# A change to a kernel

A Trainium2 kernel in raw Bass. Each change is traced through the code before it is run; then its result is given, and at the end why.

## The kernel

This version passes the check below. Parts that the changes do not touch are left out, as marked.

~~~python
from contextlib import ExitStack
import concourse.bass as bass
from concourse import mybir
ALU = mybir.AluOpType
ACT = mybir.ActivationFunctionType
AX = mybir.AxisListType
F32 = mybir.dt.float32
F32R = mybir.dt.float32r
BF16 = mybir.dt.bfloat16
P = 128
EPS = 1e-5
PAIRS = ((0, 0), (0, 1), (1, 0))
# ... lines 13 to 33 left out
def keyvals(nc, sem, x, ctx, wk, wv, wq, ident, stage, xf, pair_raw, q_landed, k_dram, v_dram):
# ... lines 35 to 46 left out
    assert odd in (32, 64, 96) and rest and full % 2 == 0 and (NX // P) % 2 == 0
# ... lines 48 to 67 left out
    def sent(tile, G):
        return 16 * sum(len(rows_of(2 * g + tile // 2)) for g in range(G))
# ... lines 70 to 79 left out
    def pieces(G):
        return sum(len(xf_pieces(t)) for t in range(2 * G))
# ... lines 82 to 95 left out
    with ExitStack() as mem:
        def sb(n, shape, dt=F32):
            return mem.enter_context(nc.sbuf_tensor("kv_" + n, shape, dt))
# ... lines 99 to 287 left out
        def _(dve):
# ... lines 289 to 324 left out
            def add(to, b, part):
                dve.tensor_tensor(to, bank[:, b, :], part, ALU.add).then_inc(by_dve, 1)
# ... lines 327 to 341 left out
            def sum_b(n):
# ... lines 343 to 346 left out
                elif n == 1:
# ... lines 348 to 350 left out
                elif n == 2:
# ... lines 352 to 404 left out
def queries(nc, sem, x, wq, ident, stage, xf, pair_raw, base, first_landed, q_dram, k_dram, k_landed, scale):
    batches, rows, hidden = x.shape
    _, d, heads, _ = q_dram.shape
# ... lines 408 to 412 left out
    NS = batches // (2 * per)
# ... lines 414 to 416 left out
    ends = [s * apart + apart - 1 for s in range(NS)]
    tiles = [(s, j, i * rows, rows, x[2 * per * s + per * j + i])
             for s in range(1, NS) for j in range(2) for i in range(per)]
# ... lines 420 to 435 left out
    with ExitStack() as mem:
        def sb(n, shape, dt=F32):
            return mem.enter_context(nc.sbuf_tensor("pr_" + n, shape, dt))
# ... lines 439 to 561 left out
        def _(act):
# ... lines 563 to 570 left out
            def high_x(s, i):
                if i in (1, 3, 4, 5):
                    wait_t(act, s, {1: 1, 3: 0, 4: 2, 5: 3}[i])
                elif s:
                    act.wait_ge(xf_full, of_set[s][len(of_set[s]) // 2 - 1 if i == 0 else -1] + 1)
                if s:
                    act.wait_ge(prod, 7 * ends[s - 1] + i + 1)
# ... lines 578 to 597 left out
            for G in range(NG):
                s = work[G][0]
                for i in range(7):
# ... lines 601 to 618 left out
                    if G == ends[s] and s + 1 < NS:
# ... lines 620 to 623 left out
        def _(dve):
# ... lines 625 to 661 left out
            def add(to, b, part):
                dve.scalar_tensor_tensor(out=to[:, :], in0=bank[:, b, :width], scalar=scale, in1=part[:, :],
                                         op0=ALU.mult, op1=ALU.add).then_inc(by_dve, 1)
            def sum_w(G, n):
# ... lines 666 to 669 left out
                elif n == 1:
                    dve.wait_ge(s_made, 4 * G + 1)
                    last = dve.tensor_tensor(sf[:, 1], sf[:, 0], r[:, 0, :half, :], ALU.subtract)
                elif n == 2:
# ... lines 674 to 678 left out
            def sum_x(s, n):
# ... lines 680 to 683 left out
                elif n == 1:
                    wait_t(dve, s, 0)
                    dve.tensor_tensor(tf[:, 1], xf[:, half:, 1, :], tf[:, 0], ALU.subtract).then_inc(t_made, 1)
                elif n == 2:
# ... lines 688 to 706 left out
            for G in range(NG):
                s = work[G][0]
                for i in range(7):
# ... lines 710 to 737 left out
                    if s + 1 < NS:
                        if G == ends[s] - 1 and i in (2, 3, 5):
                            sum_x(s + 1, (2, 3, 5).index(i))
                        if G == ends[s]:
# ... lines 742 to 749 left out
def attend(nc, sem, q_dram, k_dram, v_dram, o_dram, ident, k_raw, k_landed, o_free, ahead):
# ... lines 751 to 766 left out
    spans = ((0, split), (split, cols))
    assert left * groups == P and NC * P <= 512
# ... lines 769 to 796 left out
    with ExitStack() as mem:
        def sb(n, shape, dt=F32):
            return mem.enter_context(nc.sbuf_tensor(n, shape, dt))
# ... lines 800 to 823 left out
        def tail_blocks(b, part):
            return tail[b % 2][:, part, :].rearrange("p (g c) -> p g c", g=groups)[:, :, :left]
        def pt_of(I, part):
            _, G, t = place(I)
            if t is None:
                return pt_tail[:, part, :, :]
            if t < TG // 2:
                return pt_first[:, part, :, t * P:(t + 1) * P]
            return pt_second[G % 2][:, part, :, (t - TG // 2) * P:(t - TG // 2 + 1) * P]
        @block.sync
        def _(sp):
# ... lines 835 to 861 left out
            for b in range(batches):
                more = b + 1 < batches
                if more:
# ... lines 865 to 877 left out
        def _(pool):
# ... lines 879 to 882 left out
            pool.sem_inc(o_free[0], 16)
            pool.sem_inc(o_free[1], 16)
            def split_q(G, part, h):
                at = slice(h * split, (h + 1) * split)
                if part == 0 and h == 0:
# ... lines 888 to 890 left out
                if part == 0:
# ... lines 892 to 920 left out
            for part in range(2):
                for h in range(2):
                    split_q(0, part, h)
            for k in range(NC):
                low_v(0, k)
            for I in range(N + LAG + 1):
                if I < N:
# ... lines 928 to 931 left out
                    if t is not None and t < 3 and G + 1 < NGR:
                        for part, h in (((0, 0), (0, 1)), ((1, 0),), ((1, 1),))[t]:
                            split_q(G + 1, part, h)
# ... lines 935 to 942 left out
        def _(pe):
            def turn_k(b, g):
# ... lines 945 to 949 left out
                elif g == 3:
# ... lines 951 to 979 left out
            def weigh(G, h, s):
                b, g = divmod(G, groups)
                lo, hi = spans[h]
# ... lines 983 to 1100 left out
def second_norm_and_gates(nc, sem, source, stats, keep, x1s, x1t, ident, rank, inter, c1_raw, c2_raw, landed, c1t, c2s,
# ... lines 1102 to 1104 left out
    tiles = [(a, min(P, tokens - a)) for a in range(0, tokens, P)]
# ... lines 1106 to 1113 left out
    S = len(keep)
# ... lines 1115 to 1121 left out
    with ExitStack() as mem:
        def sb(n, shape, dt=F32):
            return mem.enter_context(nc.sbuf_tensor("mid_" + n, shape, dt))
# ... lines 1125 to 1133 left out
        def columns(g):
            return tiles[zg[g][0]][0], sum(tiles[zg[g][1] - 1])
        @block.sync
        def _(sp):
            for t, (a, n) in enumerate(tiles):
                if t < len(keep):
                    continue
# ... lines 1141 to 1157 left out
        def _(dve):
            def low_part(t):
                a, n = tiles[t]
                dve.wait_ge(high, t + 1)
                dve.tensor_tensor(x1_at(1, a, a + n), turned_ps[t % B][:, :, :n],
                                  x1_at(0, a, a + n).bitcast(F32), ALU.subtract).then_inc(low, 1)
            def low_gate(r):
# ... lines 1165 to 1169 left out
                elif r < rounds:
# ... lines 1171 to 1202 left out
            for t in range(NT):
                low_part(t)
# ... lines 1205 to 1209 left out
        def _(act):
            def high_gate(r):
# ... lines 1212 to 1215 left out
                elif r < rounds:
# ... lines 1217 to 1226 left out
            def high_part(t):
                a, n = tiles[t]
                act.wait_ge(turned, t + 1)
                act.activation(x1_at(0, a, a + n), turned_ps[t % B][:, :, :n], ACT.Copy).then_inc(high, 1)
# ... lines 1231 to 1243 left out
            for t in range(NT):
                high_part(t)
# ... lines 1246 to 1252 left out
        def _(pe):
# ... lines 1254 to 1256 left out
            def turn(t):
                a, n = tiles[t]
                if t % 2 == 0:
                    pe.wait_ge(ready_act, t // 2 + 1)
                else:
                    pe.wait_ge(ready_pool, t // 2 + 1)
                if t >= B:
                    pe.wait_ge(low, t - B + 1)
                elif t == 0:
                    pe.wait_ge(g_done, rounds - 1)
                for c in range(chunks):
                    last = pe.transpose(turned_ps[t % B][:, c, :n], raw[t][:n, c * P:(c + 1) * P], ident[:n, :n])
                last.then_inc(turned, 1)
            def factors(g):
                lo, hi = columns(g)
                gate_bank(rounds + g)
                pe.wait_ge(low, zg[g][1])
                for c in range(chunks):
                    for b in range(2):
                        last = pe.matmul(banks[:, bank_of[rounds + g], :hi - lo], c1t[:, c, :], x1_at(b, lo, hi)[:, c, :],
                                         start=(c == 0 and b == 0), stop=(c == chunks - 1 and b == 1))
                last.then_inc(g_full, 1)
            pe.wait_ge(landed, 32 * len(starts))
            for r in range(rounds):
                gate_bank(r)
                for k in range(per):
                    at = banks[:, bank_of[r], k * P:(k + 1) * P]
                    if r < 2:
                        last = pe.transpose(at, c1_raw[:, (4 * r + k) * P:(4 * r + k + 1) * P], ident[:, :])
                    else:
                        last = pe.transpose(at, c2_raw[:, per * (r - 2) + k, :], ident[:, :])
                last.then_inc(g_full, 1)
            for t in range(NT):
                turn(t)
                for g in range(NZ):
                    if t == min(zg[g][1] + 1, NT - 1) and g < NZ - 1:
                        factors(g)
            factors(NZ - 1)
class SparseTiles:
    R_HIDDEN, R_DOWN, SUMS = 5, 5, 1
    def __init__(self, sem, S, groups, per, idx, keep, value, totals, w1, w2t):
        self.S, self.groups, self.tokens = S, groups, S * P
        self.idx, self.keep, self.value, self.totals, self.w1, self.w2t = idx, keep, value, totals, w1, w2t
        self.gathered = [sem(f"row_gathered{i}") for i in range(max(self.R_HIDDEN, self.R_DOWN))]
        self.done, self.clipped = sem("row_done"), sem("value_clipped")
        dots = [("in", n % S, n // S) for n in range(S * groups)]
        sums = [("out", n % S, n // S) for n in range(S * groups)]
        bodies = groups // per - 1
        self.hidden, self.body = [], [range(0)]
        for b in range(bodies):
            first = len(self.hidden)
            mine = dots[len(dots) * b // bodies:len(dots) * (b + 1) // bodies]
            assert mine[-1][2] // per <= b + 1
            self.hidden += mine
            if b:
                self.hidden += sums[self.SUMS * (b - 1):self.SUMS * b]
            self.body.append(range(first, len(self.hidden)))
        self.down = sums[self.SUMS * (bodies - 1):]
    def earlier(self, steps, k):
        return max([j for j in range(k) if steps[j][:2] == steps[k][:2]], default=None)
    def gather(self, pool, kind, s, g, row):
        return pool.indirect_dma_start(row[:, :], None, (self.w1 if kind == "in" else self.w2t)[:, :],
                                       bass.IndirectOffsetOnAxis(self.idx[:, s, g:g + 1], 0))
    def column(self, s, g):
        return self.value[:, g * self.S + s:g * self.S + s + 1]
    def dot(self, dve, s, g, row):
        return dve.tensor_tensor_reduce(row[:, :], row[:, :], self.keep[s][:, :], 1.0, 0.0, ALU.mult, ALU.add,
                                        self.column(s, g))
    def clip(self, dve, steps):
        at = self.value[:, steps[0][2] * self.S + steps[0][1]:steps[-1][2] * self.S + steps[-1][1] + 1]
        return dve.tensor_scalar(at, at, 0.0, None, ALU.max)
    def axpy(self, dve, s, g, row, total):
        return dve.scalar_tensor_tensor(out=total[:, :], in0=row[:, :], scalar=self.column(s, g), in1=total[:, :],
                                        op0=ALU.mult, op1=ALU.add)
def hidden_layer(nc, sem, w1, x1t, c2s, zs, h_dram, ident, closed, sparsity, stored, sparse, residual, raw, landed, spare,
                 ahead):
    inter, hidden = w1.shape
    chunks, blocks = hidden // P, inter // P
    pairs = blocks // 2
    skip = sparse.tokens
    tokens = x1t.shape[3]
    tiles = 4
    width = tokens // tiles
# ... lines 1340 to 1350 stand in the diff
        at, n = k * P - skip, P if k < tt - 1 else tail
        for t in range(tiles):
            lo, hi = max(at, t * width), min(at + n, (t + 1) * width)
            if lo < hi:
                parts[t].append((k, n, lo - at, hi - at, lo - t * width, hi - t * width))
    turned = sem("w1_turned")
    high, low = sem("w1_high"), sem("w1_low")
    gated, topped, compared = sem("gated"), sem("topped"), sem("compared")
    masked, step = sem("masked"), sem("mask_step")
    summed, h_out, made = sem("h_summed"), sem("h_out"), sem("keys_made")
    waited = sem("gate_waited")
    slots = sparse.R_HIDDEN
    gathered = sparse.gathered
    base_made, idx_made, dotted, clipped = sem("base_made"), sem("idx_made"), sparse.done, sparse.clipped
    totals_in = sem("totals_in")
    with ExitStack() as mem:
        def sb(n, shape, dt=F32):
            return mem.enter_context(nc.sbuf_tensor("hid_" + n, shape, dt))
        w = [sb(f"w{i}", [P, 2, chunks, P], F32R) for i in range(2)]
        top = sb("top", [P, tt * per])
        lead = [sb(f"lead{x}", [P, pair, g], BF16) for x, g in enumerate(spans)]
        keys = sb("keys", [P, sparsity])
        key_bf = sb("key_bf", [P, sparsity, most], BF16)
        equal = [sb(f"equal{x}", [P, pair, sparsity, g], BF16) for x, g in enumerate(spans)]
        mask = [[sb(f"mask{i}_{x}", [P, pair, sparsity, g], BF16) for x, g in enumerate(spans)] for i in range(2)]
        half = sb("half", [P, pair, sparsity // 2, most], BF16)
        quarter = sb("quarter", [P, pair, sparsity // 4, most], BF16)
        h = [spare[1][:, i * tokens:(i + 1) * tokens] for i in range(2)]
        base = keys[:, :sparse.groups]
        ring = [spare[2][1], spare[0], spare[1][:, 2 * tokens:2 * tokens + hidden], sb("ring3", [P, hidden]), spare[2][0]]
        lent = [max(k for k in range(len(sparse.hidden)) if k % slots == i) for i in (0, 4)]
        gate = mem.enter_context(nc.psum_tensor("gate", [P, 2, 512], F32))
        turn = mem.enter_context(nc.psum_tensor("turn", [P, 2, 512], F32))
        acc = mem.enter_context(nc.psum_tensor("hid_acc", [P, tiles, 512], F32))
        block = mem.enter_context(nc.Block())
        w1_v = w1.rearrange("(j p) n -> j p n", p=P)
        def over_pairs(eng, body):
            body(0, 0, True, True)
            with eng.Fori(0, pairs // 2 - 1) as k:
                body(2 * k + 1, 1, True, False)
                body(2 * k + 2, 0, True, False)
            body(pairs - 1, 1, False, False)
        @block.sync
        def _(sp):
            def load(j, p):
                sp.dma_start(raw[p][:, :], w1_v[bass.ds(j, 1)].rearrange("a p n -> (a p) n")).then_inc(landed[p], 16)
            def store(j, p):
                sp.wait_ge(h_out, tiles * (j + 2))
                sp.dma_start(h_dram[bass.ds(j, 1)].rearrange("a p n -> (a p) n"), h[p][:, :]).then_inc(stored[p], 16)
            for s in range(sparse.S):
                sp.dma_start(sparse.totals[s][:, :], residual[s * P:(s + 1) * P, :]).then_inc(totals_in, 16)
            with sp.Fori(0, pairs - 1) as i:
                for p in range(2):
                    sp.wait_ge(turned, 2 * (2 * i + p + 1))
                    load(2 * i + p + 2, p)
                    store(2 * i + p, p)
            sp.wait_ge(turned, 2 * (blocks - 1))
            ahead.load_weights(sp, 0)
            sp.wait_ge(turned, 2 * blocks)
            ahead.load_weights(sp, 1)
            store(blocks - 2, 0)
            sp.wait_ge(dotted, max(lent) + 1)
            for p in range(2):
                sp.wait_ge(stored[p], 16 * (blocks // 4))
            ahead.load_left(sp, 0)
            ahead.load_left(sp, 1)
            store(blocks - 1, 1)
        @block.gpsimd
        def _(pool):
            pool.iota(keys[:, :], [[-1, sparsity]], base=sparsity, channel_multiplier=0,
                      allow_small_or_imprecise_dtypes=True).then_inc(made, 1)
            pool.wait_ge(made, 1)
            pool.tensor_scalar(key_bf[:, :, :], keys[:, :].rearrange("q (c a) -> q c a", a=1).to_broadcast(
                [P, sparsity, most]), 1.0 / P, None, ALU.mult).then_inc(made, 1)
            pool.wait_ge(made, 2)
            pool.iota(base, [[sparsity, sparse.groups]], base=sparsity, channel_multiplier=0,
                      allow_small_or_imprecise_dtypes=True).then_inc(base_made, 1)
            pool.sem_inc(stored[0], 16)
# ... lines 1429 to 1435 stand in the diff
                if k >= slots:
                    pool.wait_ge(dotted, k - slots + 1)
                sparse.gather(pool, kind, s, g, ring[k % slots]).then_inc(gathered[k % slots], 16)
        @block.tensor
        def _(pe):
            def turn_w(i, p, s):
                if s == 0:
                    pe.wait_ge(landed[p], 16 * (i + 1))
                for c in range(4):
# ... lines 1445 to 1456 stand in the diff
            def close(m, p, t):
                for x, (k, n, a, b, lo, hi) in enumerate(parts[t]):
                    x_half, at = divmod(2 * k + p, spans[0])
                    last = pe.matmul(acc[:, t, lo:hi], mask[m][x_half][:n, :, :, at].rearrange("q a b -> q (a b)"),
                                     closed[:n, a:b], start=False, stop=(x == len(parts[t]) - 1))
                last.then_inc(summed, 1)
            def sums(j, p, t):
                pe.wait_ge(h_out, tiles * j + t + 1)
                for c in range(chunks):
                    for a, b in PAIRS:
                        pe.matmul(acc[:, t, :width], w[p][:, a, c, :],
                                  x1t[:, b, c, t * width:(t + 1) * width],
                                  start=(c == 0 and (a, b) == PAIRS[0]), stop=False)
            def body(i, m, more, first):
                for p in range(2):
                    j = 2 * i + p
                    another = more or p == 0
                    early = first and p == 0
# ... lines 1475 to 1512 stand in the diff
        @block.scalar
        def _(act):
            def high_part(j, p, s):
                act.wait_ge(turned, 2 * j + s + 1)
                act.activation(w[p][:, 0, 4 * s:4 * s + 4, :], turn[:, s, :].rearrange("q (c n) -> q c n", c=4),
                               ACT.Copy).then_inc(high, 1)
            def evacuate(i, p, t):
                j = 2 * i + p
                act.wait_ge(summed, tiles * (j + 1) + t + 1)
# ... lines 1522 to 1534 stand in the diff
                last.then_inc(compared, 1)
            def body(i, m, more, first):
                for p in range(2):
                    j = 2 * i + p
                    another = more or p == 0
# ... lines 1540 to 1572 stand in the diff
        @block.vector
        def _(dve):
            def low_part(j, p, s):
# ... lines 1576 to 1589 stand in the diff
                n, g = sparsity // 2, spans[x]
                dve.wait_ge(step, 4 * (2 * i + x) + 1)
                dve.tensor_tensor(half[:, :, :, :g], equal[x][:, :, :n, :], equal[x][:, :, n:, :], ALU.max).then_inc(step, 1)
            def quartered(i, x):
                n, g = sparsity // 4, spans[x]
                dve.wait_ge(step, 4 * (2 * i + x) + 2)
                dve.tensor_tensor(quarter[:, :, :, :g], half[:, :, :n, :g], half[:, :, n:, :g], ALU.max).then_inc(step, 1)
            def leading(i, x):
                dve.wait_ge(step, 4 * (2 * i + x) + 3)
                dve.tensor_reduce(lead[x][:, :, :], quarter[:, :, :, :spans[x]].rearrange("q b c a -> q b a c"), AX.X,
                                  ALU.max).then_inc(step, 1)
            def mark(i, m, x):
                dve.wait_ge(step, 4 * (2 * i + x) + 4)
                dve.tensor_tensor(mask[m][x][:, :, :, :], equal[x][:, :, :, :],
                                  lead[x][:, :, :].rearrange("q b (c a) -> q b c a", c=1).to_broadcast(
                                      [P, pair, sparsity, spans[x]]),
                                  ALU.not_equal).then_inc(masked, 1)
            def indices(i):
                at = slice(i * per, (i + 1) * per)
                for s in range(sparse.S):
                    last = dve.scalar_tensor_tensor(
                        out=sparse.idx[:, s, at].rearrange("q (b a) -> q b a", b=2),
                        in0=lead[0][:, :, 2 * s:2 * s + 2].rearrange("q a b -> q b a"), scalar=-1.0 * P,
                        in1=base[:, at].rearrange("q (b a) -> q b a", b=2), op0=ALU.mult, op1=ALU.add)
                last.then_inc(idx_made, 1)
            def sparse_step(k):
                kind, s, g = sparse.hidden[k]
                dve.wait_ge(gathered[k % slots], 16 * (k // slots + 1))
                if kind == "in":
                    sparse.dot(dve, s, g, ring[k % slots]).then_inc(dotted, 1)
                else:
                    before = sparse.earlier(sparse.hidden, k)
                    if before is None:
                        dve.wait_ge(totals_in, 16 * sparse.S)
                    else:
                        dve.wait_ge(dotted, before + 1)
                    sparse.axpy(dve, s, g, ring[k % slots], sparse.totals[s]).then_inc(dotted, 1)
            def clip(i):
                mine = [k for k in sparse.body[i] if sparse.hidden[k][0] == "in"]
                dve.wait_ge(dotted, mine[-1] + 1)
                sparse.clip(dve, [sparse.hidden[k] for k in mine]).then_inc(clipped, 1)
            def steps(some):
                for k in some:
                    sparse_step(k)
            def tree(i, m, x, between):
                keyed(i, x)
                steps(between[:1])
                halved(i, x)
                quartered(i, x)
                steps(between[1:2])
                leading(i, x)
                steps(between[2:3])
                mark(i, m, x)
# ... lines 1643 to 1688 stand in the diff
            low_part(0, 0, 0)
            low_part(0, 0, 1)
            first_pair()
            for i in range(1, pairs):
                body(i, i % 2, i + 1 < pairs)
def project_out(nc, sem, name, left, first_stored, left_stored, weights, residual, out, w_raw, l_raw, w_landed,
                l_landed, stored, beside, stats, ahead):
    chunks, _, tokens = left.shape
    cols = 512
    halves = weights.shape[1] // cols
    per = 4
    quads = chunks // per
    whole = tokens // P
    tail = tokens - whole * P
    tiles = whole + 1
    r_landed = [sem(f"{name}_r_landed{i}") for i in range(2)]
    w_high, w_low = sem(name + "_w_high"), sem(name + "_w_low")
    l_high, l_low = sem(name + "_l_high"), sem(name + "_l_low")
    used, added = sem(name + "_used"), sem(name + "_added")
    waited, waited_pool = sem(name + "_waited"), sem(name + "_waited_pool")
    waited_dve = sem(name + "_waited_dve")
    assert whole % 2 == 0 and halves * tiles % 2 == 0
    with ExitStack() as mem:
        def sb(n, shape, dt=F32):
            return mem.enter_context(nc.sbuf_tensor(f"{name}_{n}", shape, dt))
        y = [sb(f"y{i}", [P, cols]) for i in range(2)]
        w = sb("w", [P, 2, chunks, cols], F32R)
        l = [sb(f"l{i}", [P, 2, per, P], F32R) for i in range(2)]
        res = [sb(f"res{i}", [P, cols]) for i in range(2)]
        acc = [mem.enter_context(nc.psum_tensor(f"{name}_acc{i}", [P, cols], F32)) for i in range(2)]
        block = mem.enter_context(nc.Block())
        left_v = left.rearrange("(q k) d t -> q d k t", k=per)
        w_v = weights.rearrange("(q k p) n -> q p k n", k=per, p=P)
        def over_half(eng, h, pair, body):
            base = h * tiles
            pair(base)
            with eng.Fori(0, (whole - 2) // 2) as i:
                for s in (2, 3):
                    body(2 * i + s, i + (base + s) // 2, (base + s) % 2, P)
            body(whole, (base + whole) // 2, (base + whole) % 2, tail)
        def at_tile(tt, h, rows):
            return bass.ds(tt * P, rows), slice(h * cols, (h + 1) * cols)
        @block.sync
        def _(sp):
            def load_left(tt, n, u, m, rows):
                j = n[1] * quads + u
                sp.wait_ge(l_low, 2 * quads * n[0] + j + 1)
                sp.sem_inc(waited, 1)
                sp.dma_start(l_raw[j % 2][:, :, :rows],
                             left_v[m][:, :, bass.ds(tt * P, rows)]).then_inc(l_landed[j % 2], 16)
            def load_residual(tt, h, i, p, rows):
                sp.wait_ge(added, 2 * i + p + 1)
                sp.sem_inc(waited, 1)
                sp.dma_start(res[p][:rows, :], residual[at_tile(tt, h, rows)]).then_inc(r_landed[p], 16)
            for h in range(halves):
                def pair(base):
                    for m in range(quads):
                        g = h * quads + m
                        if g == 0:
                            for before, count in first_stored:
                                sp.wait_ge(before, count)
                        if g >= 2:
                            sp.wait_ge(w_low, g + 1)
                            sp.dma_start(w_raw[g % 2][:, :, :],
                                         w_v[m, :, :, h * cols:(h + 1) * cols]).then_inc(w_landed[g % 2], 16)
                        if g >= 1:
                            load_left(0, divmod(base, 2), 2 * m, m, P)
                            load_left(1, divmod(base, 2), 2 * m + 1, m, P)
                        if m == quads // 2:
                            for t in range(2):
                                load_residual(t, h, (base + t) // 2, (base + t) % 2, P)
                    if h == 0:
                        for before, count in left_stored:
                            sp.wait_ge(before, count)
                def body(tt, i, p, rows):
                    for m in range(quads):
                        load_left(tt, (i, p), m, m, rows)
                        if m == quads // 2:
                            load_residual(tt, h, i, p, rows)
                over_half(sp, h, pair, body)
            ahead(sp)
        @block.gpsimd
        def _(pool):
            pool.sem_inc(w_low, 2)
            pool.sem_inc(l_low, 2)
            pool.sem_inc(used, 2)
            pool.sem_inc(added, 2)
            for h in range(halves):
                def body(tt, i, p, rows):
                    pool.wait_ge(added, 2 * i + p + 1 + 2)
                    pool.sem_inc(waited_pool, 1)
                    pool.dma_start(out[at_tile(tt, h, rows)], y[p][:rows, :]).then_inc(stored[p], 16)
# ... lines 1781 to 1787 left out
        def _(act):
# ... lines 1789 to 1793 left out
            for h in range(halves):
# ... lines 1795 to 1805 left out
                def body(tt, i, p, rows):
# ... lines 1807 to 1810 left out
        def _(dve):
# ... lines 1812 to 1816 left out
            def add(tt, h, i, p, rows, units):
                dve.wait_ge(used, 2 + units)
                dve.wait_ge(r_landed[p], 16 * (i + 1))
                if not isinstance(i, int) or i > 0:
                    dve.wait_ge(stored[p], 16 * i)
                dve.tensor_tensor(y[p][:rows, :], acc[p][:rows, :], res[p][:rows, :], ALU.add).then_inc(added, 1)
                if stats is not None:
                    dve.wait_ge(added, 2 * i + p + 1 + 2)
                    dve.sem_inc(waited_dve, 1)
                    dve.bn_stats(stats[:rows, tt, h, :] if isinstance(tt, int)
                                 else stats[:rows, bass.ds(tt, 1), h, :].rearrange("p a n -> p (a n)"),
                                 y[p][:rows, :])
            for h in range(halves):
# ... lines 1830 to 1842 left out
                def body(tt, i, p, rows):
                    for m in range(quads):
                        low_left((i, p), m, rows)
                        if m == 1:
                            add(tt - 1, h, i + p - 1, 1 - p, P, (2 * i + p) * quads)
# ... lines 1848 to 1851 left out
        def _(pe):
# ... lines 1853 to 1861 left out
            for h in range(halves):
# ... lines 1863 to 1869 left out
                def body(tt, i, p, rows):
# ... lines 1871 to 1885 left out
def project_down(nc, sem, left, left_stored, weights, residual, out, sparse, ahead):
    chunks, _, tokens = left.shape
# ... lines 1888 to 1892 left out
    tiles = whole + 1
# ... lines 1894 to 1897 left out
    assert sum(sizes) == chunks and max(sizes) == slots_w
# ... lines 1899 to 1904 left out
    NU = len(units)
# ... lines 1906 to 1910 left out
    assert most == ahead.most
# ... lines 1912 to 1916 left out
    steps = sparse.down
# ... lines 1918 to 1924 left out
    ends = [len(steps) * sum(room[:u + 1]) // sum(room) for u in range(NU)]
    take = [(ends[u - 1] if u else 0, ends[u]) for u in range(NU)]
    with ExitStack() as mem:
        def sb(n, shape, dt=F32):
            return mem.enter_context(nc.sbuf_tensor("w2_" + n, shape, dt))
# ... lines 1930 to 1939 left out
        def _(sp):
# ... lines 1941 to 1963 left out
            for u, (q, t, g) in enumerate(units):
# ... lines 1965 to 1977 left out
                if q == 0:
                    if u in (3, 4, 5, 6):
                        load_residual(u - 3)
                    elif g == 1 and t >= 4:
# ... lines 1982 to 1990 left out
            for s in range(sparse.S):
                sp.wait_ge(consumed, past + len(steps))
# ... lines 1993 to 1996 left out
        def _(pool):
# ... lines 1998 to 2000 left out
            for k, (kind, s, g) in enumerate(steps):
# ... lines 2002 to 2031 left out
        def _(dve):
# ... lines 2033 to 2051 left out
            def sparse_step(k):
                kind, s, g = steps[k]
                row = ring[k % slots]
                dve.wait_ge(gathered[k % slots], 16 * (rows_in[k % slots] + k // slots + 1))
                before = sparse.earlier(steps, k)
# ... lines 2057 to 2081 left out
        def _(pe):
# ... lines 2083 to 2098 left out
            for u, (q, t, g) in enumerate(units):
# ... lines 2100 to 2109 left out
                elif u % PER >= 4:
# ... lines 2111 to 2114 left out
def cross_attention_and_sparse_ffn(nc, x, ctx, wq, wk, wv, wo, c1, c2, w1, w2t, out):
# ... lines 2116 to 2123 left out
    sparsity = 64
# ... lines 2125 to 2127 left out
    with ExitStack() as ctx_all:
        def sem(name):
            return ctx_all.enter_context(nc.semaphore(name))
        def sb(mem, name, shape, dt=F32, side="left"):
            return mem.enter_context(nc.sbuf_tensor(name, shape, dt, side=side))
# ... lines 2133 to 2138 left out
        S = 3
# ... lines 2140 to 2144 left out
        early_sems, early = ctx_all.enter_context(ExitStack()), []
        mem_wo = ctx_all.enter_context(ExitStack())
        with ExitStack() as mem_k:
            def early_sem(name):
                early.append(early_sems.enter_context(nc.semaphore(name)))
                return early[-1]
# ... lines 2151 to 2175 left out
        idx = sb(ctx_all, "idx", [P, S, inter // sparsity], mybir.dt.uint32)
        value = sb(ctx_all, "value", [P, S * inter // sparsity])
        keep = [sb(ctx_all, f"keep{i}", [P, hidden]) for i in range(S)]
        with ExitStack() as mem:
            gate_cleared, gate_landed = sem("gate_cleared"), sem("gate_landed")
            x1_stats = sb(mem, "x1_stats", [P, padded // P, 2, 6])
            def beside(pool):
                load_gate_weights(pool, c1, c2, c1_raw, c2_raw, gate_cleared, gate_landed)
                for used in early:
# ... lines 2185 to 2198 left out
            mem_wo.close()
            early_sems.close()
            totals = [sb(ctx_all, f"total{i}", [P, hidden], side="right") for i in range(S)]
            sparse = SparseTiles(sem, S, inter // sparsity, 2 * P // sparsity, idx, keep, value, totals, w1, w2t)
# ... lines 2203 to 2216 left out
            hidden_layer(nc, sem, w1, x1t, c2s, zs, h_dram, ident, closed, sparsity, h_stored, sparse, x1_flat,
# ... lines 2218 to 2223 left out
def kernel(**inputs):
# ... lines 2225 to 2230 left out
    for name in _INS:
        a = _np.ascontiguousarray(inputs[name])
        arrays[f"in_{name}_dram"] = a
        args.append(nc.dram_tensor(f"in_{name}_dram", a.shape, _mybir.dt.from_np(a.dtype), kind="ExternalInput").ap())
    shape = inputs['x'].shape
    args.append(nc.dram_tensor("out_0_dram", shape, _mybir.dt.from_np(_np.dtype('float32')), kind="ExternalOutput").ap())
# ... lines 2237 to 2239 left out
~~~

## The check

Each version is built for the chip and then run in the instruction-level simulator with its race detector on. The run must end, and the outputs must be finite and agree with the reference within bounds. A version can fail by a data race, a semaphore race, a deadlock, NaN or inf, wrong values, a read of memory that it has not written, or a refusal by the build. The simulator fills memory that was never written with NaN and refuses most reads of bytes that still belong to an earlier tile. The race detector takes semaphore waits and drains, with what follows from them, as order. Queue order serves between TensorE's matmuls and transposes, except in the row-tile case below; on another engine it does not order a compute instruction's write after an earlier compute instruction's read, whatever the distance. It also counts as data races, when nothing orders them, two engines on one PSUM bank and 32-partition quadrant, reads included; two matmuls from different row tiles of one tiling mode into one bank and quadrant; and two Pool instructions in which different Q7 cores both read or both write the same 16 partitions, the cores being counted from each operand's start partition. A wait on an engine's compute instruction covers its earlier compute instructions. Most reads of SBUF or PSUM bytes last written under another tensor's name are refused, padding included.

## Change 1, to the kernel above

~~~diff
--- before.py
+++ after.py
@@ -1340,11 +1340,13 @@
     tt = zs.shape[1] // P
     tail = tokens + skip - (tt - 1) * P
     per = 2 * P // sparsity
-    picks = [(a, min(4, tt - a)) for a in range(0, tt, 4)]
+    picks = [(a, min(2, tt - a)) for a in range(0, tt, 2)]
     NP = len(picks)
-    assert NP == 4
+    assert NP == 7
+    in_half = (4, 3)
+    after = ((0, 1), (2,), (3,), (4,), (5,), (6,), (), ())
     pair = per // 2
-    spans = [sum(n for _, n in picks[2 * x:2 * x + 2]) * 2 for x in range(2)]
+    spans = [sum(n for _, n in some) * 2 for some in (picks[:in_half[0]], picks[in_half[0]:])]
     most = max(spans)
     parts = [[] for _ in range(tiles)]
     for k in range(sparse.S, tt):
@@ -1429,7 +1431,6 @@
             pool.sem_inc(stored[1], 16)
             pool.sem_inc(h_out, tiles)
             pool.sem_inc(summed, tiles)
-            pool.sem_inc(compared, 1)
             for k, (kind, s, g) in enumerate(sparse.hidden):
                 if kind == "in":
                     pool.wait_ge(idx_made, g // per + 1)
@@ -1445,12 +1446,13 @@
                     last = pe.transpose(turn[:, s, c * P:(c + 1) * P], raw[p][:, (4 * s + c) * P:(4 * s + c + 1) * P],
                                         ident[:, :])
                 last.then_inc(turned, 1)
-            def gates(i, k):
+            def gates(i, m, k):
                 a, n = picks[k]
-                pe.wait_ge(compared, NP * i + k + 1)
-                pe.sem_inc(waited, 1)
+                if not isinstance(i, int) or i > 0 or k > 1:
+                    pe.wait_ge(compared, NP * i + k - 1)
+                    pe.sem_inc(waited, 1)
                 for x in range(n):
-                    last = pe.matmul(gate[:, x // 2, (x % 2) * 2 * P:(x % 2 + 1) * 2 * P],
+                    last = pe.matmul(gate[:, (m + k) % 2, x * 2 * P:(x + 1) * 2 * P],
                                      zs[:, (a + x) * P:(a + x + 1) * P], c2s[:, bass.ds(i * 2 * P, 2 * P)],
                                      start=True, stop=True)
                 last.then_inc(gated, 1)
@@ -1475,38 +1477,34 @@
                     late = first and p == 1
                     pe.wait_ge(low, 2 * j + 2)
                     if early:
+                        gates(0, 0, 0)
+                        gates(0, 0, 1)
                         for t in range(tiles):
-                            gates(0, t)
                             sums(j, p, t)
-                        turn_w(0, 1, 0)
-                        turn_w(0, 1, 1)
+                            gates(0, 0, t + 2)
+                            if t == 1:
+                                turn_w(0, 1, 0)
+                                turn_w(0, 1, 1)
+                        gates(0, 0, 6)
                         pe.wait_ge(masked, 2)
                         for t in range(tiles):
                             close(m, p, t)
-                        gates(1, 0)
+                        gates(1, 1, 0)
+                        gates(1, 1, 1)
                         continue
-                    sums(j, p, 0)
-                    if p == 0:
-                        pe.wait_ge(masked, 2 * (i + 1))
-                    close(m, p, 0)
-                    if late:
-                        gates(1, 1)
-                    if another:
-                        turn_w(i + p, 1 - p, 0)
-                    if more and not first:
-                        gates(i + 1, 2 * p)
-                    sums(j, p, 1)
-                    close(m, p, 1)
-                    if late:
-                        gates(1, 2)
-                    if another:
-                        turn_w(i + p, 1 - p, 1)
-                    sums(j, p, 2)
-                    close(m, p, 2)
-                    if more:
-                        gates(i + 1, 2 * p + 1)
-                    sums(j, p, 3)
-                    close(m, p, 3)
+                    for t in range(tiles):
+                        sums(j, p, t)
+                        if (p, t) == (0, 0):
+                            pe.wait_ge(masked, 2 * (i + 1))
+                        close(m, p, t)
+                        if another and t < 2:
+                            turn_w(i + p, 1 - p, t)
+                        if late:
+                            for k in ((2, 3), (4,), (5, 6), ())[t]:
+                                gates(1, 1, k)
+                        elif more:
+                            for k in after[4 * p + t]:
+                                gates(i + 1, 1 - m, k)
             turn_w(0, 0, 0)
             turn_w(0, 0, 1)
             over_pairs(pe, body)
@@ -1522,13 +1520,13 @@
                 if t == 0:
                     act.wait_ge(stored[p], 16 * (i + 1))
                 act.activation(h[p][:, t * width:(t + 1) * width], acc[:, t, :width], ACT.Relu).then_inc(h_out, 1)
-            def signs(i, k):
+            def signs(i, m, k):
                 a, n = picks[k]
                 x_half, at = divmod(2 * a, spans[0])
                 act.wait_ge(topped, NP * i + k + 1)
                 if not isinstance(i, int) or i > 0:
-                    act.wait_ge(masked, 2 * (i - 1) + k // 2 + 1)
-                values = gate[:, :, :].rearrange("q a (b c) -> q (a b) c", c=sparsity)
+                    act.wait_ge(masked, 2 * (i - 1) + k // in_half[0] + 1)
+                values = gate[:, (m + k) % 2, :].rearrange("q (b c) -> q b c", c=sparsity)
                 for x in range(n * per):
                     last = act.activation(equal[x_half][:, x % pair, :, at + x // pair], values[:, x, :], ACT.Sign,
                                           bias=top[:, a * per + x:a * per + x + 1])
@@ -1540,33 +1538,29 @@
                     early = first and p == 0
                     late = first and p == 1
                     if early:
-                        for k in range(NP):
-                            signs(0, k)
+                        for k in range(4):
+                            signs(0, 0, k)
+                        high_part(1, 1, 0)
+                        high_part(1, 1, 1)
+                        for k in range(4, NP):
+                            signs(0, 0, k)
+                        for t in range(tiles):
+                            evacuate(i, p, t)
+                        signs(1, 1, 0)
+                        signs(1, 1, 1)
+                        continue
                     if another:
                         act.wait_ge(summed, tiles * (j + 1))
-                    if early:
-                        high_part(j + 1, 1 - p, 0)
-                        high_part(j + 1, 1 - p, 1)
-                        for t in range(tiles):
-                            evacuate(i, p, t)
-                        signs(1, 0)
-                        continue
-                    evacuate(i, p, 0)
-                    if late:
-                        signs(1, 1)
-                    if another:
-                        high_part(j + 1, 1 - p, 0)
-                    if more and not late:
-                        signs(i + 1, 2 * p)
-                    evacuate(i, p, 1)
-                    if late:
-                        signs(1, 2)
-                    if another:
-                        high_part(j + 1, 1 - p, 1)
-                    evacuate(i, p, 2)
-                    if more:
-                        signs(i + 1, 2 * p + 1)
-                    evacuate(i, p, 3)
+                    for t in range(tiles):
+                        evacuate(i, p, t)
+                        if another and t < 2:
+                            high_part(j + 1, 1 - p, t)
+                        if late:
+                            for k in ((2, 3), (4,), (5, 6), ())[t]:
+                                signs(1, 1, k)
+                        elif more:
+                            for k in after[4 * p + t]:
+                                signs(i + 1, 1 - m, k)
             high_part(0, 0, 0)
             high_part(0, 0, 1)
             over_pairs(act, body)
@@ -1576,14 +1570,14 @@
                 dve.wait_ge(high, 2 * j + s + 1)
                 dve.tensor_tensor(w[p][:, 1, 4 * s:4 * s + 4, :], turn[:, s, :].rearrange("q (c n) -> q c n", c=4),
                                   w[p][:, 0, 4 * s:4 * s + 4, :].bitcast(F32), ALU.subtract).then_inc(low, 1)
-            def largest(i, k):
+            def largest(i, m, k):
                 a, n = picks[k]
                 g = n * per
-                values = gate[:, :, :].rearrange("q a (b c) -> q (a b) c", c=sparsity)[:, :g, :]
+                values = gate[:, (m + k) % 2, :].rearrange("q (b c) -> q b c", c=sparsity)[:, :g, :]
                 dve.wait_ge(gated, NP * i + k + 1)
                 dve.tensor_reduce(top[:, a * per:a * per + g], values, AX.X, ALU.max, negate=True).then_inc(topped, 1)
             def keyed(i, x):
-                dve.wait_ge(compared, NP * i + 2 * x + 3)
+                dve.wait_ge(compared, NP * i + sum(in_half[:x + 1]))
                 dve.tensor_tensor(equal[x][:, :, :, :], equal[x][:, :, :, :], key_bf[:, :, :spans[x]].rearrange(
                     "q (b c) a -> q b c a", b=1).to_broadcast([P, pair, sparsity, spans[x]]), ALU.add).then_inc(step, 1)
             def halved(i, x):
@@ -1643,46 +1637,45 @@
                 if x == 0:
                     indices(i)
             def first_pair():
-                for x in range(2):
-                    largest(0, 2 * x)
-                    largest(0, 2 * x + 1)
-                    tree(0, 0, x, ())
+                for k in range(4):
+                    largest(0, 0, k)
                 low_part(1, 1, 0)
                 low_part(1, 1, 1)
-                largest(1, 0)
-                largest(1, 1)
+                largest(0, 0, 4)
+                largest(0, 0, 5)
+                tree(0, 0, 0, ())
+                largest(0, 0, 6)
+                tree(0, 0, 1, ())
+                largest(1, 1, 0)
+                largest(1, 1, 1)
                 low_part(2, 0, 0)
-                largest(1, 2)
+                largest(1, 1, 2)
+                largest(1, 1, 3)
                 low_part(2, 0, 1)
+                largest(1, 1, 4)
                 tree(1, 1, 0, ())
-                largest(1, 3)
+                largest(1, 1, 5)
+                largest(1, 1, 6)
                 tree(1, 1, 1, ())
             def body(i, m, more):
                 mine = list(sparse.body[i])
-                cuts = (0, 2, 4, 9, 10, 10, len(mine)) if more else (0, 3, 6, 9, 12, 15, len(mine))
-                a, b, c, d, e, f = [mine[cuts[n]:cuts[n + 1]] for n in range(6)]
+                ends = (1, 3, 6, 8, 8, 10, 11, len(mine)) if more else (2, 4, 6, 8, 10, 12, 14, len(mine))
+                part = [mine[a:b] for a, b in zip((0,) + ends, ends)]
                 if i > 1:
                     dve.wait_ge(clipped, i - 1)
-                low_part(2 * i + 1, 1, 0)
-                if more:
-                    largest(i + 1, 0)
-                steps(a)
-                low_part(2 * i + 1, 1, 1)
-                steps(b)
-                if more:
-                    largest(i + 1, 1)
-                steps(c)
-                if more:
-                    low_part(2 * i + 2, 0, 0)
-                    largest(i + 1, 2)
-                    tree(i + 1, 1 - m, 0, d)
-                    low_part(2 * i + 2, 0, 1)
-                    steps(e)
-                    largest(i + 1, 3)
-                    tree(i + 1, 1 - m, 1, f)
-                    steps(f[3:])
-                else:
-                    steps(d + e + f)
+                for x in range(8):
+                    if x < 2:
+                        low_part(2 * i + 1, 1, x)
+                    if more:
+                        if x in (4, 5):
+                            low_part(2 * i + 2, 0, x - 4)
+                        for k in after[x]:
+                            largest(i + 1, 1 - m, k)
+                        if x == 4:
+                            tree(i + 1, 1 - m, 0, ())
+                        if x == 6:
+                            tree(i + 1, 1 - m, 1, ())
+                    steps(part[x])
                 clip(i)
             dve.wait_ge(made, 2)
             dve.wait_ge(base_made, 1)
~~~

### Trace

1. The hunks, in order.
- Setup: `picks` go from 4 tiles to 2, `NP` from 4 to 7; `in_half = (4, 3)`, the schedule `after`, and `spans` from the halves.
- Pool: `pool.sem_inc(compared, 1)` is removed.
- `gates(i, m, k)`: new wait on `compared`, writes one bank `gate[:, (m + k) % 2, :]`.
- PE `body`: new order of `gates`, `sums`, `close`, `turn_w`.
- `signs`: bank, `masked` count; reads `gate`, `top`, writes `equal`.
- ACT `body`: new order; the early trip loses its wait on `summed`.
- `largest`, `keyed`: bank, and the counts on `gated` and `compared`.
- `first_pair` and DVE `body`: new order and new cuts of the sparse steps.

2. Shapes. The old assert gave `tt` 13 to 16; the new one needs 13 or 14. The line that fixes `zs.shape[1]` is left out, so this cannot be settled from the page. With `per` = 4 and `pair` = 2, the first four picks hold 8 tiles, so `spans[0]` = 16 as before. The second half holds 5 or 6 tiles, 10 or 12. In `signs`, pick 4 has a = 8 and `divmod(16, 16)` = (1, 0); pick 6 has a = 12, giving (1, 8), with columns to 9 or 11. All are inside `equal[1]`. `top` columns `a * per + x` do not overlap. Tensor sizes do not grow.

3. Banks. Is the bank of a pick stable across pairs? The global pick is n = 7i + k; 7 is odd and m = i % 2, so (m + k) % 2 = n % 2. Picks alternate banks, also over the pair boundary. Two tiles fill 2 x 256 = 512 fp32, one bank. Each matmul has `start=True` on disjoint columns and nothing accumulates, so the clearing of bits over the whole bank, which the Trainium skill's PSUM page describes, does no harm.

4. Bank reuse. Pick n must wait for the signs of pick n - 2, which bring `compared` to n - 1. The line is `pe.wait_ge(compared, NP * i + k - 1)`, exactly n - 1 with the pool's extra increment gone. Pair 0, k = 0, 1 skip it (fresh banks). Pair 1, k = 0 waits for 6. `signs` waits `topped` >= n + 1, so the DVE read of the bank precedes it. PE, DVE and ACT therefore never meet in one bank: `largest` on n + 1 and `signs` on n use different ones.

5. `top` and `equal`. Can `largest(i + 1, k)` overwrite `top` while ACT reads it for `signs(i, k)`? It waits `gated` for pick 7(i+1)+k, and that gate waited `compared` >= 7(i+1)+k-1, which exceeds 7i+k+1. Closed. `signs(i, k)` waits `masked` >= 2(i-1) + k // 4 + 1, the `mark(i - 1, x)` of its own half. `keyed` waits 7i + 4, then 7i + 7, the last `signs` of each half.

6. Pair 0 by hand for a cycle.
PE: gates 0, 1, sums 0, gate 2 (`compared` 1), sums 1, gate 3 (2), both turns, sums 2, gate 4 (3), sums 3, gate 5 (4), gate 6 (5), `masked` 2, closes, then gates (1,0) and (1,1) on 6 and 7.
ACT: signs 0 to 3, high parts 2 and 3, signs 4 to 6, evacuations, signs (1,0), (1,1).
DVE: largest 0 to 3, low parts of j = 1, largest 4, 5, tree 0, largest 6, tree 1, largest (1,0), (1,1).
Largest 3 needs gate 3, hence signs 1, hence topped 2: available. The high parts need the turns, which PE reaches after gate 3. Tree 0 needs compared 4; tree 1 needs 7, from signs 6, whose topped 7 precedes tree 1. No cycle.

7. Second block of pair 0. PE waits low 4 (met by the low parts of j = 1), does sums, close 0, turn, gates (1,2) on 8 and (1,3) on 9. ACT evacuates 0, makes the high part of j = 2, then signs 2, 3. DVE takes the low part, largest 2, 3, the next low part, largest 4, tree 0. At t = 1, gate 4 needs 10 (signs 2), and the turn precedes it. At t = 2, gate 5 needs 11 and gate 6 needs 12, signs 4, made at ACT's t = 1. Tree 1 waits for 14 after largest 5, 6. The queues advance.

8. Middle pair i. PE p = 0 places gates 0,1 / 2 / 3 / 4 and p = 1 places 5 / 6. ACT follows `after` behind each evacuation and DVE uses the same table with x = 4p + t. At x = 4 the low part of j = 2i + 2 needs ACT past signs 4, whose topped comes at x = 3, and PE past low 4i + 4, met at x = 1. At x = 5 the high part comes after signs 5, whose topped comes at x = 4. Tree 0 at x = 4 needs signs 3, tree 1 at x = 6 needs signs 6. The last pair has `more` False and issues neither gates nor signs. No cycle.

9. The lost wait. The early trip no longer runs `act.wait_ge(summed, tiles * (j + 1))`. It guarded `w[1 - p]` against sums of block j - 1; for j = 0 no such block exists. Block 1 still waits for 8 before writing `w[0]`. Does the pool's increment of 4 now leave a wait ambiguous? `evacuate(0, 0, 0)` waits for 5; PE makes only 4 before ACT evacuates, so 5 requires the pool's 4 and one close. Nor can `compared` now be met by two engines.

10. `mask` and `turn`. `tree(i + 1, 1 - m, x)` overwrites what closes of pair i - 1 read. Both trees stand after the low part of 2i + 1, which follows a high part behind `summed` >= 4(2i + 1), so those closes are done. In `body`, `turn_w` always follows `pe.wait_ge(low, 2 * j + 2)`; the early turns follow low 2.

11. `half`, `quarter`, `lead` on DVE: queue order alone would not serve, but each `step` wait counts the new `keyed`, issued after the old readers, and covers them.

12. Sparse steps. The slices of `mine` are contiguous from 0 and end at its length. With S = 3 and four groups a pair, a body has at least 12 dots; an end of 14 past the length yields only a short or empty slice. `idx_made` for body i needs `indices(i)`, run in an earlier body. `clip` still waits for the last dot.

13. Forecast. The riskiest new access is the one-bank gate write with two picks in flight; `pe.wait_ge(compared, NP * i + k - 1)` closes it. What remains is the unseen `tt` and the detector's treatment of `summed`. No fault follows from the printed lines, so a pass is expected.

Verdict before the run: it passes the check (chance of passing: 87 in 100).

### Result

The version passed the check. It also gave the right result on a Trainium2 chip.

## Why change 1 passed

A near version failed with a semaphore race:

~~~text
SemaphoreRace: PE (I-31332) waits for semaphore $237 compared >= 2, which can be met by Pool (I-30406) (incremented it to 1), Activation (I-32527) (incremented it to 2) and also by Activation (I-32527) (incremented it to 2), Activation (I-32536) (incremented it to 3): on hardware the wait may pass after either.
~~~

From that version to this one:

~~~diff
--- before.py
+++ after.py
@@ -1432,5 +1432,4 @@
             pool.sem_inc(h_out, tiles)
             pool.sem_inc(summed, tiles)
-            pool.sem_inc(compared, 1)
             for k, (kind, s, g) in enumerate(sparse.hidden):
                 if kind == "in":
@@ -1451,5 +1450,5 @@
                 a, n = picks[k]
                 if not isinstance(i, int) or i > 0 or k > 1:
-                    pe.wait_ge(compared, NP * i + k)
+                    pe.wait_ge(compared, NP * i + k - 1)
                     pe.sem_inc(waited, 1)
                 for x in range(n):
@@ -1579,5 +1578,5 @@
                 dve.tensor_reduce(top[:, a * per:a * per + g], values, AX.X, ALU.max, negate=True).then_inc(topped, 1)
             def keyed(i, x):
-                dve.wait_ge(compared, NP * i + sum(in_half[:x + 1]) + 1)
+                dve.wait_ge(compared, NP * i + sum(in_half[:x + 1]))
                 dve.tensor_tensor(equal[x][:, :, :, :], equal[x][:, :, :, :], key_bf[:, :, :spans[x]].rearrange(
                     "q (b c) a -> q b c a", b=1).to_broadcast([P, pair, sparsity, spans[x]]), ALU.add).then_inc(step, 1)
~~~

The place most open to breakage was the count on `compared`. The new `gates` skips its wait for the first two picks of pair 0, so the first wait PE meets is for k = 2.

In the near version Pool still issued `pool.sem_inc(compared, 1)`, and that wait was `NP * i + k`, which is 2. The message names both ways to reach 2: Pool's increment followed by Activation's first, or two Activation increments with Pool's still outstanding. Nothing ordered Pool before Activation.

In the kernel before the change, `pe.wait_ge(compared, NP * i + k + 1)` asked for 1 at the first pick. Only Pool could supply it, because `signs` needs that gate's result, so Pool's increment came first.

The passing version drops Pool's increment and lowers the PE and DVE thresholds by one. Only Activation then counts, in queue order, and `NP * i + k - 1` names the signs of the pick two earlier, the last use of that bank. The deciding rule lies behind the message: an increment that a wait did not count, and that is large enough to stand in for one it counted, must be ordered after the wait or after the increments it counted, and here Pool's is ordered after neither. In the near version either route includes the first signs, so wrong data on a chip looks unlikely (not run).

The trace in hindsight. Steps 4 and 9 decided it: step 4 counts the bank wait "with the pool's extra increment gone", and step 9 states that `compared` cannot be met by two engines. Step 9 gives that in one sentence, without saying that the skipped first waits are what would have left Pool's increment unordered.

Step 2 left `tt` open because its defining line is left out. The build's acceptance of `assert NP == 7` settles it as 13 or 14. The doubt on `summed` in step 13 is settled for the checker: `evacuate(0, 0, 0)` waits for 5, and PE can supply only 4 before it.

To carry over. When a change skips the first waits on a semaphore that another engine has pre-incremented, check whether any remaining wait forces that increment to come first. If none does, nothing orders it before or after a later wait or after the increments that wait counts, and it is large enough to stand in for one of those, that threshold can be met by different increments.
